# A change to a kernel

A Trainium2 kernel in raw Bass. Each change is traced through the code before it is run; then its result is given, and at the end why.

## The inputs

From the reference program:

~~~python
kernel_name = 'mk_seq_preln_d2_jaxref_r8_fc35a2'
~~~

The reference program's inputs, by name, type and shape:

~~~text
L0_attn_x: float32 [16, 256, 256]
L0_attn_wq: float32 [256, 256]
L0_attn_wk: float32 [256, 256]
L0_attn_wv: float32 [256, 256]
L0_attn_wo: float32 [256, 256]
L0_ffn_w_gate_up: float32 [2048, 256]
L0_ffn_w_down: float32 [256, 1024]
L1_attn_Wq: float32 [256, 256]
L1_attn_bq: float32 [256]
L1_attn_Wk: float32 [256, 64]
L1_attn_bk: float32 [64]
L1_attn_Wv: float32 [256, 64]
L1_attn_bv: float32 [64]
L1_attn_Wo: float32 [64, 256]
L1_attn_bo: float32 [256]
L1_ffn_Wg: float32 [8, 256]
L1_ffn_W1: float32 [8, 176, 256]
L1_ffn_W2: float32 [8, 176, 256]
L1_ffn_W3: float32 [8, 256, 176]
~~~

## The kernel

This version passes the check below. Parts that the changes do not touch are left out, as marked.

~~~python
from contextlib import ExitStack
import numpy as np
import concourse.bass as bass
from concourse import mybir
F32 = mybir.dt.float32
F32R = mybir.dt.float32r
BF16 = mybir.dt.bfloat16
I32 = mybir.dt.int32
U32 = mybir.dt.uint32
ALU = mybir.AluOpType
ACT = mybir.ActivationFunctionType
AX = mybir.AxisListType
# ... lines 13 to 85 left out
def build(nc, x_in, wqkv0, wo0, w_ff0, wq1, wkv1, bq1, bkv1, wo1, bo1, w_moe, w_tail, w_gate,
          c_cos0, c_sin0, c_ident, c_mask, c_tri, c_base, c_count, c_pick, out):
    ctx = ExitStack()
    with ctx:
# ... lines 90 to 115 left out
        setup = Names()
        setup.tick = ctx.enter_context(nc.semaphore("su_tick"))
        setup.x_first = ctx.enter_context(nc.semaphore("su_x_first"))
        setup.x_rest = ctx.enter_context(nc.semaphore("su_x_rest"))
        setup.w_raw = ctx.enter_context(nc.semaphore("su_w_raw"))
        setup.w_hi = ctx.enter_context(nc.semaphore("su_w_hi"))
        setup.k_ones = ctx.enter_context(nc.semaphore("su_k_ones"))
        setup.wo_raw = ctx.enter_context(nc.semaphore("su_wo_raw"))
        setup.w_lo = ctx.enter_context(nc.semaphore("su_w_lo"))
        setup.const = ctx.enter_context(nc.semaphore("su_const"))
        setup.const_cp = ctx.enter_context(nc.semaphore("su_const_cp"))
        setup.raw1 = ctx.enter_context(nc.semaphore("su_raw1"))
        setup.sum1 = ctx.enter_context(nc.semaphore("su_sum1"))
        setup.hi1 = ctx.enter_context(nc.semaphore("su_hi1"))
        setup.lo1 = ctx.enter_context(nc.semaphore("su_lo1"))
        setup.spare = ctx.enter_context(nc.semaphore("su_spare"))
# ... lines 132 to 691 left out
        def attention(region):
# ... lines 693 to 698 left out
            S.ln_rs = ctx.enter_context(nc.semaphore(f"a_ln_rs"))
# ... lines 700 to 967 left out
            def act_xn(act, s):
                act.wait_ge(S.ln_rs, s * 4 + 4)
# ... lines 970 to 1059 left out
            def v_ln(dve, s):
# ... lines 1061 to 1070 left out
                if live(s - 1):
                    dve.wait_ge(S.ln_rs, (s - 1) * 4 + 4)
# ... lines 1073 to 1207 left out
            def p_ln(pool, s):
# ... lines 1209 to 1212 left out
                nc.gpsimd.tensor_scalar(rs[:, 0, 0:NT], mv[:, 0:NT, 1], EPS, None, ALU.add).then_inc(S.ln_rs, 1)
                pool.wait_ge(S.ln_rs, s * 4 + 1)
                nc.gpsimd.tensor_tensor(rs[:, 1, 0:NT], rs[:, 0, 0:NT], half[:, 0:NT], ALU.pow).then_inc(S.ln_rs, 1)
                pool.wait_ge(S.ln_rs, s * 4 + 2)
                plain(pool)
                for j in range(NT):
                    nc.gpsimd.tensor_scalar(nmr[:, j:j + 1], mv[:, j, 0:1], rs[:, 1, j:j + 1], -1.0,
                                            ALU.mult, ALU.mult).then_inc(S.ln_rs, 1)
# ... lines 1221 to 1302 left out
            return dict(pe=pe_step0, act=act_step0, dve=v_step0, pool=p_step0, sp=sp_step0, ln=S, ln_tiles=NSEQ * NT,
                        first_ln=v_ln, first_xT=v_xT,
                        ahead=3, behind=2, first=2)
        def second_layer(R, route):
# ... lines 1307 to 1326 left out
            S.ln_rs = ctx.enter_context(nc.semaphore("b_ln_rs"))
# ... lines 1328 to 1599 left out
            def act_xn(act, s):
                act.wait_ge(S.ln_rs, s * 4 + 4)
# ... lines 1602 to 1733 left out
            def v_ln(dve, s):
# ... lines 1735 to 1742 left out
                if live(s - 1):
                    dve.wait_ge(S.ln_rs, s * 4)
# ... lines 1745 to 1873 left out
            def p_ln(pool, s):
# ... lines 1875 to 1878 left out
                rstd(pool, S.ln_rs, s * 4, 0, 2)
# ... lines 1880 to 1965 left out
        def first_ln(eng, engine, old, new):
            if engine == "dve":
                eng.wait_ge(old["ln"].ln_mv, old["ln_tiles"])
# ... lines 1969 to 1971 left out
        def run_attention(eng, layer, engine, following, t0=None):
# ... lines 1973 to 1987 left out
        RA = Names()
# ... lines 1989 to 2003 left out
        RA.xn, RA.on = RA.rot2[:, 0], RA.rot2[:, 1]
# ... lines 2005 to 2021 left out
        RB.on = rb("on", [P, NT, 4 * HD])
# ... lines 2023 to 2049 left out
        RR.both = rb("r_both", [P, 2, NT, NEXP])[:, :, :, :]
# ... lines 2051 to 2107 left out
        A0 = attention(RA)
# ... lines 2109 to 2112 left out
        raw0 = RA.v[:, :, :, :, :].rearrange("p a j h d -> p (a j h d)")
        NW0 = NC * (W0 + E)
        NQ1 = NC * E
        rawg = rawm[:, 2 * E + 2 * P:]
        def prepare_layer1(dve, part):
            if part == 0:
                dve.wait_ge(setup.raw1, 16 * 13)
                nc.vector.memset(sum1[:, :], 0.0)
                nc.vector.memset(sumb[0:64, :], 0.0)
                dve.drain().then_inc(setup.sum1, 1)
                dve.wait_ge(setup.sum1, 3)
                for c in range(NC):
                    nc.vector.tensor_reduce(
                        sum1[:, c * E:c * E + 64].rearrange("p (k d) -> p k d", k=4),
                        rawm[:, c * E:(c + 1) * E].rearrange("p (k g d) -> p k d g", k=4, g=4), axis=AX.X, op=ALU.add)
                    nc.vector.tensor_copy(sum1[:, c * E + 64:c * E + 192], rawm[:, 2 * E + c * P:2 * E + (c + 1) * P])
                nc.vector.tensor_reduce(sumb[0:64, 0:64].rearrange("p (k d) -> p k d", k=4),
                                        rawo[0:64, E:2 * E].rearrange("p (k g d) -> p k d g", k=4, g=4),
                                        axis=AX.X, op=ALU.add)
                nc.vector.tensor_copy(sumb[0:64, 64:192], rawo[0:64, 2 * E:2 * E + P])
                nc.vector.tensor_copy(sumb[0:64, E:2 * E], rawo[0:64, 3 * E:4 * E])
                dve.drain().then_inc(setup.sum1, 1)
            elif part == 1:
                dve.wait_ge(setup.sum1, 4)
                nc.vector.tensor_copy(wat_hi[:, 0:NQ1], sum1[:, :])
                nc.vector.tensor_copy(wat_hi[0:64, NQ1:NQ1 + E], rawo[0:64, 0:E])
                nc.vector.tensor_copy(RB.pick[:, :, :], pickraw)
                nc.vector.tensor_copy(wg_hi[:, :], rawg[:, 0:NC * NEXP])
                nc.vector.tensor_copy(bias[:, :], sumb[0:64, :])
                dve.drain().then_inc(setup.lo1, 1)
            elif part == 2:
                dve.wait_ge(setup.lo1, 1)
                nc.vector.tensor_tensor(wat_lo[:, 0:NQ1], sum1[:, :], wat_hi[:, 0:NQ1].bitcast(F32), ALU.subtract)
                nc.vector.tensor_tensor(wat_lo[0:64, NQ1:NQ1 + E], rawo[0:64, 0:E],
                                        wat_hi[0:64, NQ1:NQ1 + E].bitcast(F32), ALU.subtract)
                nc.vector.tensor_tensor(wg_lo[:, :], rawg[:, 0:NC * NEXP], wg_hi[:, :].bitcast(F32), ALU.subtract)
                nc.vector.tensor_tensor(bias[32:64, :], sumb[32:64, :], bias[32:64, :].bitcast(F32), ALU.subtract)
                dve.drain().then_inc(setup.lo1, 3)
        block = ctx.enter_context(nc.Block())
        @block.sync
        def _(sp):
            x_v = x_in.rearrange("b (j p) e -> p (b j) e", p=P)
            sp.dma_start(x[:, 0:2 * NT, :], x_v[:, 0:2 * NT, :]).then_inc(setup.x_first, 16)
            for dst, src in ((cos0, c_cos0), (sin0, c_sin0)):
                sp.dma_start(dst[:, :, :], src).then_inc(setup.const, 16)
            sp.dma_start(ident[:, :], c_ident).then_inc(setup.const, 16)
            sp.dma_start(tri[:, :, :], c_tri).then_inc(setup.const, 16)
            sp.dma_start(wstage[:, 0:P], c_mask).then_inc(setup.const, 16)
            sp.dma_start(raw0[:, 0:NC * W0].rearrange("p (c n) -> p c n", c=NC),
                         wqkv0.rearrange("(c p) n -> p c n", p=P)).then_inc(setup.w_raw, 16)
            sp.dma_start(raw0[:, NC * W0:NW0].rearrange("p (c n) -> p c n", c=NC),
                         wo0.rearrange("(c p) n -> p c n", p=P)).then_inc(setup.wo_raw, 16)
            sp.dma_start(x[:, 2 * NT:, :], x_v[:, 2 * NT:, :]).then_inc(setup.x_rest, 16)
            sp.wait_ge(setup.const_cp, 3)
            sp.wait_ge(setup.k_ones, 3)
            run_attention(sp, A0, "sp", B1)
            end_of_phase(sp, 1)
            sp.dma_start(rawm[:, 0:2 * E].rearrange("p (c n) -> p c n", c=NC),
                         wq1.rearrange("(c p) n -> p c n", p=P)).then_inc(setup.raw1, 16)
            sp.dma_start(rawm[:, 2 * E:2 * E + 2 * P].rearrange("p (c n) -> p c n", c=NC),
                         wkv1.rearrange("(c p) n -> p c n", p=P)).then_inc(setup.raw1, 16)
            sp.dma_start(rawo[0:64, 0:E], wo1).then_inc(setup.raw1, 16)
            sp.dma_start(rawg[:, 0:NC * NEXP].rearrange("p (c n) -> p c n", c=NC),
                         w_gate.rearrange("(c p) n -> p c n", p=P)).then_inc(setup.raw1, 16)
            sp.dma_start(pickraw, c_pick).then_inc(setup.raw1, 16)
            sp.wait_ge(setup.sum1, 2)
            for row in (0, 32):
                sp.dma_start(rawo[row:row + 1, E:2 * E], bq1).then_inc(setup.raw1, 16)
                sp.dma_start(rawo[row:row + 1, 2 * E:2 * E + P], bkv1).then_inc(setup.raw1, 16)
                sp.dma_start(rawo[row:row + 1, 3 * E:4 * E], bo1).then_inc(setup.raw1, 16)
            sp.dma_start(base_and_lane, c_base).then_inc(setup.raw1, 16)
            sp.dma_start(RR.counting[:, :], c_count).then_inc(setup.raw1, 16)
            for grp in TOKENS:
                spare = x_sorted[bass.ds(grp.row + NEXP * grp.cap, grp.tiles * P), :].rearrange("(i p) e -> p i e", p=P)
                sp.dma_start(spare, RR.zeros.rearrange("p (o e) -> p o e", o=1).to_broadcast([P, grp.tiles, E]))\
                    .then_inc(setup.spare, 16)
            B1["run"](sp, "sp")
            sp.wait_ge(setup.spare, 16 * len(TOKENS))
            X1["sp"](sp)
            end_of_phase(sp, 2)
# ... lines 2193 to 2203 stand in the diff
            pool.wait_ge(setup.const_cp, 3)
            run_attention(pool, A0, "pool", B1, t0=-2)
            end_of_phase(pool, 1)
            nc.gpsimd.memset(RB.v[:, :, :, :, HD:2 * HD], 1.0)
            pool.drain().then_inc(setup.hi1, 1)
            pool.wait_ge(setup.sum1, 2)
            B1["run"](pool, "pool")
            X1["pool"](pool)
            end_of_phase(pool, 2)
        @block.scalar
        def _(act):
            A0["act"](act, -3, 1)
            for n, part in enumerate((slice(0, NC * W0), slice(NC * W0, NW0))):
                act.wait_ge((setup.w_raw, setup.wo_raw)[n], 16)
                nc.scalar.copy(wat_hi[:, part], raw0[:, part]).then_inc(setup.w_hi, 1)
            act.wait_ge(setup.hi1, 1)
            run_attention(act, A0, "act", B1, t0=-2)
            end_of_phase(act, 1)
            B1["run"](act, "act")
            X1["act"](act)
            end_of_phase(act, 2)
        @block.vector
        def _(dve):
            A0["first_ln"](dve, 0)
            dve.wait_ge(setup.const, 80)
            nc.vector.tensor_copy(identb[:, :], ident[:, :]).then_inc(setup.const_cp, 1)
            nc.vector.tensor_copy(maskb[:, 0, :], wstage[:, 0:P]).then_inc(setup.const_cp, 1)
            nc.vector.memset(ones[:, :].bitcast(F32), 1.0).then_inc(setup.const_cp, 1)
            A0["first_xT"](dve, 0, 0, 5)
            for n, part in enumerate((slice(0, NC * W0), slice(NC * W0, NW0))):
                dve.wait_ge(setup.w_hi, n + 1)
                nc.vector.tensor_tensor(wat_lo[:, part], raw0[:, part], wat_hi[:, part].bitcast(F32),
                                        ALU.subtract).then_inc(setup.w_lo, 1)
            run_attention(dve, A0, "dve", B1, t0=-2)
            end_of_phase(dve, 1)
            nc.vector.memset(rawo[0:64, E:4 * E], 0.0).then_inc(setup.sum1, 1)
            nc.vector.memset(RR.zeros, 0.0)
            nc.vector.memset(RR.oneb, 1.0)
            for half_of in range(2):
                nc.vector.memset(RR.lower[64 * half_of:64 * half_of + 64, :], float(half_of))
            nc.vector.memset(RB.mT[:, :].bitcast(F32), 0.0)
            dve.drain().then_inc(setup.sum1, 1)
            B1["run"](dve, "dve")
            X1["dve"](dve)
            end_of_phase(dve, 2)
        @block.tensor
        def _(pe):
            pe.wait_ge(setup.const_cp, 3)
            A0["pe"](pe, -3, 1)
            pe.wait_ge(setup.w_lo, 1)
            A0["pe"](pe, -2, 0)
            pe.wait_ge(setup.w_lo, 2)
            run_attention(pe, A0, "pe", B1, t0=-1)
            end_of_phase(pe, 1)
            B1["run"](pe, "pe")
            X1["pe"](pe)
            end_of_phase(pe, 2)
def constants():
    f = np.float32
    inv = (f(1.0) / np.power(f(10000.0), np.arange(0, HD, 2, dtype=f) / f(HD))).astype(f)
    ang = (np.arange(T, dtype=f)[:, None] * inv[None, :]).astype(f)
    c, s = np.cos(ang).astype(f), np.sin(ang).astype(f)
    cos = np.concatenate([c, c], 1).reshape(NT, P, HD).transpose(1, 0, 2)
    sin = np.concatenate([-s, s], 1).reshape(NT, P, HD).transpose(1, 0, 2)
    ident = np.eye(P, dtype=f)
    mask = np.where(np.arange(P)[None, :] > np.arange(P)[:, None], f(MASK), f(0.0)).astype(f)
    tri = np.broadcast_to(np.tril(np.ones((NEXP, NEXP), f), -1), (P, NEXP, NEXP))
    base = np.array([[g.row + e * g.cap for e in range(NEXP)] for g in TOKENS], f)
    base = np.concatenate([np.broadcast_to(base.reshape(1, -1), (P, base.size)), np.arange(P, dtype=f)[:, None]], 1)
    count = np.broadcast_to(np.arange(MOST, dtype=f), (P, MOST))
    pick = np.zeros((64, 4, P), f)
    for h in range(4):
        pick[h, h] = pick[32 + h, h] = 1.0
    return {k: np.ascontiguousarray(v) for k, v in
            dict(c_cos0=np.repeat(cos, 4, axis=2), c_sin0=np.repeat(sin, 4, axis=2),
                 c_ident=ident, c_mask=mask, c_tri=tri, c_base=base, c_count=count, c_pick=pick).items()}
def kernel(**inputs):
    import concourse.bacc as bacc
    from concourse.bass_utils import run_bass_kernel_spmd as run
    i = {k: np.asarray(v) for k, v in inputs.items()}
# ... lines 2284 to 2321 left out
~~~

## The check

Each version is built for the chip and then run in the instruction-level simulator with its race detector on. The run must end, and the outputs must be finite and agree with the reference within bounds. A version can fail by a data race, a semaphore race, a deadlock, NaN or inf, wrong values, a read of memory that it has not written, or a refusal by the build. The simulator fills memory that was never written with NaN and refuses most reads of bytes that still belong to an earlier tile.

## Change 1, to the kernel above

~~~diff
--- before.py
+++ after.py
@@ -2193,11 +2193,13 @@
         @block.gpsimd
         def _(pool):
             nc.gpsimd.memset(half[:, :], -0.5).then_inc(setup.k_ones, 1)
+            pool.wait_ge(setup.k_ones, 1)
+            A0["pool"](pool, -3, 1)
+            pool.wait_ge(A0["ln"].ln_rs, 4)
             for n, b in enumerate((32, 96)):
                 pool.wait_ge(setup.k_ones, n + 1)
                 nc.gpsimd.memset(RA.K[b:b + 32, :, :, :].bitcast(F32), 1.0).then_inc(setup.k_ones, 1)
             pool.wait_ge(setup.k_ones, 3)
-            A0["pool"](pool, -3, 1)
             pool.wait_ge(setup.w_lo, 2)
             nc.gpsimd.memset(RA.v[:, :, :, :, HD:2 * HD], 1.0)
             pool.drain().then_inc(setup.hi1, 1)
~~~

### Trace

1. The diff has one hunk, on the Pool queue. After the memset of `half`, it adds `pool.wait_ge(setup.k_ones, 1)`. `A0["pool"](pool, -3, 1)` moves from after the K memsets and `pool.wait_ge(setup.k_ones, 3)` to just after the new wait. A new `pool.wait_ge(A0["ln"].ln_rs, 4)` follows it. The two `RA.K` memsets and the wait for 3 now come later. Touched: `half`, `rs`, `nmr`, `mv`, `RA.K`, semaphores `k_ones` and `ln_rs`. No shape or index changes.

2. What does the moved call run? `pool=p_step0` has its body left out; the arguments (-3, 1) with `ahead=3` suggest the layer-norm of sequence 0, as in `A0["act"](act, -3, 1)`. The printed part of `p_ln` does `rs[:,0] = mv + EPS` with `.then_inc(S.ln_rs, 1)`, waits `s*4+1`, does the pow with `half`, waits `s*4+2`, calls `plain(pool)`, then NT ops on `nmr`, each incrementing by 1.

3. How far does `ln_rs` count for s = 0? One from the add, one from the pow, NT from the loop. `act.wait_ge(S.ln_rs, s * 4 + 4)` expects four per sequence, so NT = 2 and the count after s = 0 is exactly 4. The new wait for 4 can be met by this call alone provided it runs `p_ln` for s = 0. If it did not, `ln_rs` would stay at 0 and Pool would hang. The act and dve streams start with `A0["act"](act, -3, 1)` and `A0["first_ln"](dve, 0)`, and `run_attention(pool, ..., t0=-2)` continues from the step after -3. With `ahead=3`, step -3 is sequence 0, so `p_ln(pool, 0)` belongs there.

4. Is `half` written before the pow reads it? The memset increments `k_ones` to 1 on completion, and the added wait for 1 precedes the call. Before the change the wait for 3 covered this; the new one covers the same write with the same producer, so that removed ordering is replaced.

5. Does p_ln depend on something after it on Pool? Its input `mv` comes from dve, in `A0["first_ln"](dve, 0)`, which runs first on dve and needs `x_first`, a DMA that is first on sp. Those do not need `k_ones`. The four omitted lines 1209 to 1212 probably wait for `ln_mv`; they are not shown. On dve nothing printed ahead of `first_ln` waits for Pool: `live(s-1)` is false for s = 0. No cycle.

6. Who waits on `k_ones`? sp has `sp.wait_ge(setup.k_ones, 3)` before its attention; Pool itself waits 1, n+1 and 3. The first loop trip waits 1 (already met), memset to 2; the second waits 2, memset to 3; then wait 3. Each value is reached by a serial chain, so no two different increments can meet one wait ambiguously. sp is now later, since K ones come after layer-norm, but the layer-norm needs only loads sp issued earlier.

7. Does anyone read or write `RA.K` earlier than the memsets now? The readers of K rows 32 and 96 are matmuls in attention steps. Pe does `A0["pe"](pe, -3, 1)`, then waits `w_lo` 1, does step -2 part 0, waits `w_lo` 2. K is projected from weights, so no K read comes before those. Which wait orders the K ones before their reader? Act's `act.wait_ge(setup.hi1, 1)` follows Pool's drain, which is after `k_ones` 3; sp's wait at 3 also survives. All these still follow the memsets in Pool order with the wait at 3. Pe runs without such a wait in print, but its dependence on act or sp output is unchanged, since `hi1` still trails the memsets.

8. Can a K projection write overlap the ones at rows 32..63 and 96..127? Formerly the memsets could run at the beginning, before anything else; now they follow `ln_rs` 4. Writers of K are in steps from -2, where dve reaches `run_attention(dve, ..., t0=-2)` after `w_hi` 2, without a printed wait on Pool. `A0["pe"](pe, -2, 0)` may start after `w_lo` 1, and its rotated result could reach K through sp copies; sp waits for `k_ones` 3 before `run_attention`. That wait closes the sp route. Another engine's direct write would fall on the data rows, whose layout is left out.

9. Does the added `ln_rs` wait disturb another semaphore use? It only reads. The next Pool increment, for s = 1, comes in `run_attention` after it, and s = 0 accounts for values 1 to 4 exactly. It also waits out `nmr` writes before the memsets, which touch other bytes.

10. `plain(pool)` is a helper whose body is not printed; being called earlier it might depend on setup state. Its printed use is between two ops of the same routine, and it ran at the same place inside `p_ln` before.

11. Weighed: the riskiest item is the later `RA.K` memset against the first K readers, closed by `sp.wait_ge(setup.k_ones, 3)` and the `hi1` drain after `pool.wait_ge(setup.k_ones, 3)`. The early read of `half` is closed by `pool.wait_ge(setup.k_ones, 1)`. The forecast is that the check passes.

Verdict before the run: it passes the check (chance of passing: 85 in 100).

### Result

The version passed the check. It also gave the right result on a Trainium2 chip.

## Why change 1 passed

A near version failed with a data race:

~~~text
RaceCondition: Serialization hazard (Pool instruction with Q7 core 2 writing SBUF partitions 32-47 then Pool instruction with Q7 core 0 writing SBUF partitions 32-47): the earlier instruction is Pool instruction #10 and engine Pool is only synchronized with Pool instructions through #8 when the current instruction issues; two Q7 cores both reading, or both writing, the same 16 SBUF partitions at the same time can corrupt data and hang the Pool engine (seen on trn2 hardware). Make the Pool engine wait for the earlier instruction's completion before it issues the current one.
Earlier instruction:
[cut]
~~~

From that version to this one:

~~~diff
--- before.py
+++ after.py
@@ -2196,4 +2196,5 @@
             pool.wait_ge(setup.k_ones, 1)
             A0["pool"](pool, -3, 1)
+            pool.wait_ge(A0["ln"].ln_rs, 4)
             for n, b in enumerate((32, 96)):
                 pool.wait_ge(setup.k_ones, n + 1)
~~~

The easiest break is on the Pool queue itself. `A0["pool"](pool, -3, 1)` ends, in the printed part of `p_ln`, with the `nmr` loop after `pool.wait_ge(S.ln_rs, s * 4 + 2)`. The next Pool write is the `RA.K` memset with `b = 32`. Cores count from the operand's start partition, so core 0 of that memset writes partitions 32-47. In an instruction that starts at partition 0, core 2 writes 32-47. Different bytes do not help, because the hazard is two cores on the same 16 partitions.

The near version lacks only `pool.wait_ge(A0["ln"].ln_rs, 4)`. Its message names core 2, then core 0, on partitions 32-47, with Pool synchronized through #8 and the earlier instruction being #10. That is likely an `nmr` write against the `b = 32` memset. `pool.wait_ge(setup.k_ones, n + 1)` is already met at 1, so it orders nothing there.

For s = 0 the add, the pow and two `nmr` ops make 4, so the added wait completes all of them. The rule comes from the message. The Trainium skill's GPSIMD page agrees that consecutive Pool instructions are no barrier between cores.

The other two junctions keep their waits: `n + 1` = 2 before the `b = 96` memset, and `pool.wait_ge(setup.k_ones, 3)` before the `RA.v` memset. In the original, that wait for 3 stood between the memsets and the moved call.

The trace in hindsight. The outcome was reached by a wrong cause: the trace never weighed two Q7 cores on the same partitions. Step 9 came nearest, noting that the new wait finishes the `nmr` writes, but it set this aside because the memsets "touch other bytes". The bytes do differ; the 16 partitions do not.

Step 11 is false in "the riskiest item is the later `RA.K` memset against the first K readers": the near run shows the risk is that memset against the Pool write before it.

Steps 3 and 4 recount correctly: NT = 2, `ln_rs` reaches 4, and `half` is covered by the wait for 1. Steps 2, 5, 7, 8 and 10 lean on left-out bodies. The pass settles their doubts about a hang and about the K readers in the simulator; the chip gave the right result in the run reported.

To carry over. When Pool instructions are reordered so that operands with different start partitions become neighbours, work out which core serves each 16 partitions in both, and look for a wait on the earlier one's completion even where the bytes differ.
